# A change to a kernel

A Trainium2 kernel in Tile for eight cores. Each change is traced through the code before it is run; then its result is given, and at the end why.

## The reference

~~~python
import numpy as np
import jax
import jax.numpy as jnp
def _softmax(x, axis=-1):
    return jax.nn.softmax(x, axis=axis)
def _gelu(x):
    return jax.nn.gelu(x, approximate=True)
def _silu(x):
    return jax.nn.silu(x)
def _sigmoid(x):
    return jax.nn.sigmoid(x)
def _layernorm(x, axis=-1, eps=1e-05):
    m = jnp.mean(x, axis=axis, keepdims=True)
    v = jnp.var(x, axis=axis, keepdims=True)
    return (x - m) / jnp.sqrt(v + eps)
def _scatter_add(tgt, idx, src, axis=0):
    return tgt.at[idx].add(src)
def _segment_sum(src, seg, n):
    return jax.ops.segment_sum(src, seg, n)
kernel_name = 'mk_adaln_d1_jaxref_r8_66064e'
def setup_float32(seed: int=0):
    np.random.seed(seed)
    _w = jnp.asarray
    def _L0_attn_setup():
        import jax, jax.numpy as jnp
        import numpy as np
        H = 16
        def _split_heads(t):
            B, N, D = t.shape
            return t.reshape(B, N, H, D // H).transpose(0, 2, 1, 3)
        key = jax.random.key(0)
        ks = jax.random.split(key, 9)
        B, N, D = (4, 512, 128)
        mk = lambda k, shape: jax.random.normal(k, shape, dtype=jnp.float32) * 0.02
        return {'x': jax.random.normal(ks[0], (B, N, D), dtype=jnp.float32), 'Wq': mk(ks[1], (D, D)), 'bq': mk(ks[2], (D,)), 'Wk': mk(ks[3], (D, D)), 'bk': mk(ks[4], (D,)), 'Wv': mk(ks[5], (D, D)), 'bv': mk(ks[6], (D,)), 'Wo': mk(ks[7], (D, D)), 'bo': mk(ks[8], (D,))}
    _L0_attn_in = _L0_attn_setup()
    def _L0_ffn_setup():
        import jax, jax.numpy as jnp
        import numpy as np
        D = 128
        E = 8
        K = 2
        DF = 512
        B, S = (2, 256)
        EPS_LN = 1e-05
        EPS_TOPK = 1e-08
        def _xavier(key, shape, fan_in, fan_out, dtype=jnp.float32):
            bound = float(np.sqrt(6.0 / (fan_in + fan_out)))
            return jax.random.uniform(key, shape, dtype, -bound, bound)
        key = jax.random.key(0)
        kx, kg, k1, k2 = jax.random.split(key, 4)
        return {'x': jax.random.normal(kx, (B, S, D), jnp.float32), 'gamma': jnp.ones((D,), jnp.float32), 'beta': jnp.zeros((D,), jnp.float32), 'Wg': _xavier(kg, (E, D), D, E), 'bg': jnp.zeros((E,), jnp.float32), 'W1': _xavier(k1, (E, DF, D), D, DF), 'b1': jnp.zeros((E, DF), jnp.float32), 'W2': _xavier(k2, (E, D, DF), DF, D), 'b2': jnp.zeros((E, D), jnp.float32)}
    _L0_ffn_in = _L0_ffn_setup()
    _L0_c = _w((lambda *s: np.random.randn(*s).astype(np.float32) * 0.05)(8, 128))
    _L0_wmod = _w((lambda *s: np.random.randn(*s).astype(np.float32) * 0.05)(128, 6 * 128) * 128 ** (-0.5))
    _d = {'L0_attn_x': _L0_attn_in['x'], 'L0_attn_Wq': _L0_attn_in['Wq'], 'L0_attn_bq': _L0_attn_in['bq'], 'L0_attn_Wk': _L0_attn_in['Wk'], 'L0_attn_bk': _L0_attn_in['bk'], 'L0_attn_Wv': _L0_attn_in['Wv'], 'L0_attn_bv': _L0_attn_in['bv'], 'L0_attn_Wo': _L0_attn_in['Wo'], 'L0_attn_bo': _L0_attn_in['bo'], 'L0_ffn_gamma': _L0_ffn_in['gamma'], 'L0_ffn_beta': _L0_ffn_in['beta'], 'L0_ffn_Wg': _L0_ffn_in['Wg'], 'L0_ffn_bg': _L0_ffn_in['bg'], 'L0_ffn_W1': _L0_ffn_in['W1'], 'L0_ffn_b1': _L0_ffn_in['b1'], 'L0_ffn_W2': _L0_ffn_in['W2'], 'L0_ffn_b2': _L0_ffn_in['b2'], 'L0_c': _L0_c, 'L0_wmod': _L0_wmod}
    _x0 = _d['L0_attn_x']
    _d['L0_attn_x'] = jax.random.normal(jax.random.fold_in(jax.random.key(0), 1), (8, 512, 128), dtype=_x0.dtype)
    del _x0
    return _d
def reference_float32(L0_attn_x, L0_attn_Wq, L0_attn_bq, L0_attn_Wk, L0_attn_bk, L0_attn_Wv, L0_attn_bv, L0_attn_Wo, L0_attn_bo, L0_ffn_gamma, L0_ffn_beta, L0_ffn_Wg, L0_ffn_bg, L0_ffn_W1, L0_ffn_b1, L0_ffn_W2, L0_ffn_b2, L0_c, L0_wmod):
    def _L0_attn_ref(x, Wq, bq, Wk, bk, Wv, bv, Wo, bo):
        import jax, jax.numpy as jnp
        import numpy as np
        H = 16
        def _split_heads(t):
            B, N, D = t.shape
            return t.reshape(B, N, H, D // H).transpose(0, 2, 1, 3)
        B, N, D = x.shape
        d_head = D // H
        s = (d_head ** 0.5) ** (-0.25)
        q = _split_heads(x @ Wq + bq)
        _ = x @ Wk + bk
        v = _split_heads(x @ Wv + bv)
        q = jax.nn.softmax(q, axis=-1) * s
        k = jax.nn.softmax(q, axis=-2) * s
        ctx = jnp.einsum('bhnd,bhne->bhde', k, v)
        attn = jnp.einsum('bhnd,bhde->bhne', q, ctx)
        attn = attn.transpose(0, 2, 1, 3).reshape(B, N, D)
        return attn @ Wo + bo
    def _L0_ffn_ref(x, gamma, beta, Wg, bg, W1, b1, W2, b2):
        import jax, jax.numpy as jnp
        import numpy as np
        D = 128
        E = 8
        K = 2
        DF = 512
        B, S = (2, 256)
        EPS_LN = 1e-05
        EPS_TOPK = 1e-08
        def _xavier(key, shape, fan_in, fan_out, dtype=jnp.float32):
            bound = float(np.sqrt(6.0 / (fan_in + fan_out)))
            return jax.random.uniform(key, shape, dtype, -bound, bound)
        b, s, d = x.shape
        mu = jnp.mean(x, axis=-1, keepdims=True)
        var = jnp.mean((x - mu) ** 2, axis=-1, keepdims=True)
        xn = (x - mu) / jnp.sqrt(var + EPS_LN) * gamma + beta
        xf = xn.reshape(-1, d)
        logits = xf @ Wg.T + bg
        probs = jax.nn.softmax(logits, axis=-1)
        tp, ti = jax.lax.top_k(probs, K)
        tp = tp / (jnp.sum(tp, axis=-1, keepdims=True) + EPS_TOPK)
        w = jnp.sum(jax.nn.one_hot(ti, E, dtype=xf.dtype) * tp[..., None], axis=1)
        h = jax.nn.gelu(jnp.einsum('td,efd->tef', xf, W1) + b1, approximate=False)
        y = jnp.einsum('tef,edf->ted', h, W2) + b2
        out = jnp.einsum('ted,te->td', y, w)
        return x + out.reshape(b, s, d)
    x = L0_attn_x
    mod = (_silu(L0_c) @ L0_wmod).reshape(L0_c.shape[0], 6, 1, -1)
    sa, ca, ga, sb, cb, gb = (mod[:, 0], mod[:, 1], mod[:, 2], mod[:, 3], mod[:, 4], mod[:, 5])
    ga = (2 * (ga >= 0) - 1) * jnp.maximum(jnp.abs(ga), 0.25)
    gb = (2 * (gb >= 0) - 1) * jnp.maximum(jnp.abs(gb), 0.25)
    h = _layernorm(x, axis=-1) * (1 + ca) + sa
    x = x + ga * _L0_attn_ref(h, L0_attn_Wq, L0_attn_bq, L0_attn_Wk, L0_attn_bk, L0_attn_Wv, L0_attn_bv, L0_attn_Wo, L0_attn_bo)
    h = _layernorm(x, axis=-1) * (1 + cb) + sb
    x = x + gb * _L0_ffn_ref(h, L0_ffn_gamma, L0_ffn_beta, L0_ffn_Wg, L0_ffn_bg, L0_ffn_W1, L0_ffn_b1, L0_ffn_W2, L0_ffn_b2)
    return x
_drawn_inputs = setup_float32
def setup_float32(seed=0):
    import zlib
    import numpy as np
    out = dict(_drawn_inputs(seed))
    spreads = {'L0_ffn_gamma': (1.0, 0.2),
     'L0_ffn_beta': (0.0, 0.307),
     'L0_ffn_bg': (0.0, 0.529),
     'L0_ffn_b1': (0.0, 0.526),
     'L0_ffn_b2': (0.0, 0.432)}
    factors = {'L0_attn_Wq': 8.0,
     'L0_attn_bq': 8.0,
     'L0_attn_Wv': 8.0,
     'L0_attn_bv': 8.0,
     'L0_attn_Wo': 8.0,
     'L0_attn_bo': 8.0}
    for name, (base, spread) in spreads.items():
        noise = np.random.default_rng([zlib.crc32(name.encode()), seed]).standard_normal(out[name].shape)
        drawn = base * np.exp(spread * noise) if base else spread * noise
        out[name] = jnp.asarray(drawn.astype(out[name].dtype))
    for name, factor in factors.items():
        out[name] = (out[name] * factor).astype(out[name].dtype)
    return out
def setup_inputs():
    return {k: jnp.asarray(v).astype(jnp.bfloat16) for k, v in setup_float32(0).items()}
def reference(**inputs):
    out = reference_float32(**{k: v.astype(jnp.float32) for k, v in inputs.items()})
    return jax.tree.map(lambda v: v.astype(jnp.bfloat16), out)
~~~

## The kernel

This version passes the check below.

~~~python
import contextlib
from concourse import mybir
F32 = mybir.dt.float32
BF = mybir.dt.bfloat16
ALU = mybir.AluOpType
ACT = mybir.ActivationFunctionType
AX = mybir.AxisListType
ET = mybir.EngineType
def input_shard_spec():
    ax = ("core_a", "core_b", "hbm")
    return {"L0_attn_x": (ax, None, None), "L0_c": (ax, None)}
def kernel(tc, ins, outs):
    nc = tc.nc
    with contextlib.ExitStack() as ctx:
        ctx.enter_context(tc.manual_schedule(engines={ET.Activation, ET.PE, ET.DVE, ET.Pool, ET.SP}))
        _body(tc, nc, ins, outs[0], ctx)
def _body(tc, nc, ins, out, ctx):
    V, S, G, T, SP = nc.vector, nc.scalar, nc.gpsimd, nc.tensor, nc.sync
    P, J, D, H, E, DF = 128, 4, 128, 16, 8, 512
    s = float((8 ** 0.5) ** (-0.25))
    cp = ctx.enter_context(tc.tile_pool(name="const", bufs=1))
    wp = ctx.enter_context(tc.tile_pool(name="work", bufs=1))
    gp = ctx.enter_context(tc.tile_pool(name="gel", bufs=7))
    ph = ctx.enter_context(tc.psum_pool(name="ph", bufs=3))
    pt = ctx.enter_context(tc.psum_pool(name="pt", bufs=2))
    py = ctx.enter_context(tc.psum_pool(name="py", bufs=3))
    def c(shape, dt, name):
        return cp.tile(shape, dt, name=name)
    def w_(shape, dt, name):
        return wp.tile(shape, dt, name=name)
    S.preload_act_table_set("natural_log_exp_and_others")
    x = c([P, J, D], BF, "x")
    SP.dma_start(out=x[:], in_=ins["L0_attn_x"][0].rearrange("(p j) d -> p j d", p=P))
    ccol = c([P, 1], BF, "ccol")
    gam = c([P, 2], BF, "gam")
    wmod = c([P, 6, D], BF, "wmod")
    wqv = c([P, 2, D], BF, "wqv")
    b1 = c([1, E * DF], BF, "b1")
    with nc.allow_non_contiguous_dma(reason="128 element columns"):
        S.dma_start(out=ccol[:], in_=ins["L0_c"].rearrange("o d -> d o"))
        S.dma_start(out=wmod[:], in_=ins["L0_wmod"].rearrange("d (k f) -> d k f", k=6))
        SP.dma_start(out=wqv[:, 0, :], in_=ins["L0_attn_Wq"][:, :])
        SP.dma_start(out=wqv[:, 1, :], in_=ins["L0_attn_Wv"][:, :])
        SP.dma_start(out=gam[:, 0:1], in_=ins["L0_ffn_gamma"].rearrange("(d o) -> d o", o=1))
        SP.dma_start(out=gam[:, 1:2], in_=ins["L0_ffn_beta"].rearrange("(d o) -> d o", o=1))
        SP.dma_start(out=b1[:], in_=ins["L0_ffn_b1"].rearrange("(o e) f -> o (e f)", o=1))
    w1t = c([P, 1, E * DF], BF, "w1t")
    SP.dma_start_transpose(out=w1t[:], in_=ins["L0_ffn_W1"].rearrange("e f d -> (e f) d"))
    wo = c([P, D], BF, "wo")
    SP.dma_start(out=wo[:], in_=ins["L0_attn_Wo"][:, :])
    bo = c([1, D], BF, "bo")
    SP.dma_start(out=bo[:], in_=ins["L0_attn_bo"][None, :])
    wg = c([E, D], BF, "wg")
    SP.dma_start(out=wg[:], in_=ins["L0_ffn_Wg"][:, :])
    bg = c([1, E], BF, "bg")
    SP.dma_start(out=bg[:], in_=ins["L0_ffn_bg"][None, :])
    b2 = c([E, D], BF, "b2")
    SP.dma_start(out=b2[:], in_=ins["L0_ffn_b2"][:, :])
    w2t = c([P, 4, E * D], BF, "w2t")
    SP.dma_start_transpose(out=w2t[:], in_=ins["L0_ffn_W2"].rearrange("e d f -> (e d) f"))
    bqv = c([P, 2, D], BF, "bqv")
    G.memset(bqv[:], 0.0)
    G.dma_start(out=bqv[0:1, 0, :], in_=ins["L0_attn_bq"][None, :])
    G.dma_start(out=bqv[0:1, 1, :], in_=ins["L0_attn_bv"][None, :])
    ident = c([P, P], BF, "ident")
    G.memset(ident[:], 0.0)
    G.affine_select(out=ident[:], in_=ident[:], compare_op=ALU.not_equal, fill=1.0, base=0,
                    pattern=[[-1, P]], channel_multiplier=1)
    drop = c([P, P], BF, "drop")
    G.affine_select(out=drop[:], in_=ident[:], compare_op=ALU.not_equal, fill=-1.0, base=-127,
                    pattern=[[0, P]], channel_multiplier=1)
    mask = c([P, H, 8], BF, "mask")
    G.memset(mask[:], s * s)
    G.affine_select(out=mask[:], in_=mask[:], compare_op=ALU.is_ge, fill=0.0, base=0,
                    pattern=[[-8, H], [0, 8]], channel_multiplier=1)
    G.affine_select(out=mask[:], in_=mask[:], compare_op=ALU.is_ge, fill=0.0, base=7,
                    pattern=[[8, H], [0, 8]], channel_multiplier=-1)
    half = c([P, 64], F32, "half")
    G.memset(half[:], -0.5)
    ones = c([P, P], BF, "ones")
    V.memset(ones[:], 1.0)
    negs = c([P, P], BF, "negs")
    V.memset(negs[:], -1.0)
    epst = c([P, 1], F32, "epst")
    V.memset(epst[:], 1e-5)
    elast = c([1, P], BF, "elast")
    V.memset(elast[:], 0.0)
    V.memset(elast[:, P - 1:P], 1.0)
    xn3 = w_([P, J, D], BF, "xn3")
    V.memset(xn3[:, :, D - 1:D], 1.0)
    def warm(n):
        dps = py.tile([P, 4, P], F32, name="dps", tag="y")
        for _ in range(n):
            T.matmul(dps[:], lhsT=ones[:], rhs=ones[:].unsqueeze(1).to_broadcast([P, 4, P]), start=True, stop=True)
    def rstd_act(var_ap, n, name):
        ln = w_([P, n], F32, name + "ln")
        S.activation(out=ln[:], in_=var_ap, func=ACT.Ln, bias=epst[:])
        r = w_([P, n], F32, name + "rs")
        S.activation(out=r[:], in_=ln[:], func=ACT.Exp, scale=-0.5)
        return r
    def rstd_of(var_ap, n, name):
        r = w_([P, n], F32, name + "rs")
        G.tensor_scalar_add(r[:], var_ap, 1e-5)
        G.tensor_tensor(out=r[:], in0=r[:], in1=half[:, 0:n], op=ALU.pow)
        return r
    st1 = w_([P, J, 6], F32, "st1")
    mv1 = w_([P, J, 2], F32, "mv1")
    xn1 = w_([P, J, D], BF, "xn1")
    h1t = w_([P, J, P], BF, "h1t")
    en = w_([P, 1], F32, "en")
    S.activation(out=en[:], in_=ccol[:], func=ACT.Exp, scale=-1.0)
    V.bn_stats(out=st1[:, 0, :], in_=x[:, 0, :])
    V.bn_stats(out=st1[:, 1, :], in_=x[:, 1, :])
    V.tensor_scalar_add(en[:], en[:], 1.0)
    V.bn_aggr(out=mv1[:, 0, :], in_=st1[:, 0, :])
    V.bn_aggr(out=mv1[:, 1, :], in_=st1[:, 1, :])
    V.reciprocal(en[:], en[:])
    V.bn_stats(out=st1[:, 2, :], in_=x[:, 2, :])
    sil = w_([P, 1], F32, "sil")
    V.tensor_tensor(out=sil[:], in0=en[:], in1=ccol[:], op=ALU.mult)
    V.bn_stats(out=st1[:, 3, :], in_=x[:, 3, :])
    shl = w_([P, 2], BF, "shl")
    V.tensor_copy(out=shl[:, 0:1], in_=sil[:])
    V.bn_aggr(out=mv1[:, 2, :], in_=st1[:, 2, :])
    V.bn_aggr(out=mv1[:, 3, :], in_=st1[:, 3, :])
    V.tensor_tensor(out=shl[:, 1:2], in0=sil[:], in1=shl[:, 0:1], op=ALU.subtract)
    r1 = [rstd_act(mv1[:, 2 * h:2 * h + 2, 1], 2, "l1%d" % h) for h in range(2)]
    warm(8)
    mcol_ps = pt.tile([P, 2], F32, name="mcol_ps", tag="t")
    for k in range(2):
        for i in range(2):
            T.matmul(mcol_ps[:, k:k + 1], lhsT=wmod[:, k, :], rhs=shl[:, i:i + 1], start=(i == 0), stop=(i == 1))
    def ln1(hf):
        h1_ps = pt.tile([P, 2, P], BF, name="h1_ps", tag="t")
        for i, j in enumerate((2 * hf, 2 * hf + 1)):
            V.tensor_scalar(out=xn1[:, j, :], in0=x[:, j, :], scalar1=mv1[:, j, 0:1], scalar2=r1[hf][:, i:i + 1],
                            op0=ALU.subtract, op1=ALU.mult)
            T.transpose(h1_ps[:, i, :], xn1[:, j, :], ident[:])
        return h1_ps
    h1a = ln1(0)
    mcol = w_([P, 2], F32, "mcol")
    V.tensor_copy(out=mcol[:, 0:1], in_=mcol_ps[:, 0:1])
    V.tensor_scalar_add(mcol[:, 1:2], mcol_ps[:, 1:2], 1.0)
    h1b = ln1(1)
    V.tensor_scalar(out=h1t[:, 0:2, :], in0=h1a[:], scalar1=mcol[:, 1:2], scalar2=mcol[:, 0:1],
                    op0=ALU.mult, op1=ALU.add)
    S.activation(out=h1t[:, 2:4, :], in_=h1b[:], func=ACT.Identity, scale=mcol[:, 1:2], bias=mcol[:, 0:1])
    q_ps = []
    for hf in range(2):
        qp = ph.tile([P, 2, 2, D], F32, name="qp", tag="h")
        q_ps.append(qp)
        T.matmul(qp[:], lhsT=ones[:], rhs=bqv[:].unsqueeze(1).to_broadcast([P, 2, 2, D]), start=True, stop=False)
    for hf in range(2):
        for i in range(2):
            T.matmul(q_ps[hf][:, i], lhsT=h1t[:, 2 * hf + i, :], rhs=wqv[:], start=False, stop=(i == 1))
    sbc = w_([P, 2, P], BF, "sbc")
    for i in range(2):
        V.tensor_copy(out=sbc[:, i, :], in_=shl[:, i:i + 1].to_broadcast([P, P]))
    gamf = c([P, 2], F32, "gamf")
    V.tensor_copy(out=gamf[:], in_=gam[:])
    R = c([P, P], BF, "R")
    V.tensor_scalar_mul(R[:], drop[:], gamf[:, 0:1])
    V.tensor_copy(out=R[:, P - 1:P], in_=gam[:, 1:2])
    w1f = c([P, E, DF], BF, "w1f")
    def fold_w1(ex):
        fp = ph.tile([P, DF], F32, name="fp", tag="h")
        T.matmul(fp[:], lhsT=R[:], rhs=w1t[:, 0, ex * DF:(ex + 1) * DF], start=True, stop=False)
        T.matmul(fp[:], lhsT=elast[:], rhs=b1[:, ex * DF:(ex + 1) * DF], start=False, stop=True)
        S.copy(out=w1f[:, ex, :], in_=fp[:])
    mrow_ps = py.tile([P, 4, D], F32, name="mrow_ps", tag="y")
    for i in range(2):
        T.matmul(mrow_ps[:], lhsT=sbc[:, i, :], rhs=wmod[:, 2:6, :], start=(i == 0), stop=(i == 1))
    warm(1)
    v = w_([P, J, D], BF, "v")
    qs = w_([P, J, H, 8], BF, "qs")
    qt = w_([P, J, P], BF, "qt")
    mneg = w_([P, 2], F32, "mneg")
    mr = c([P, 4, D], F32, "mr")
    qmax = w_([P, J, H], F32, "qmax")
    qd = w_([P, J, H, 8], F32, "qd")
    e = w_([P, J, H, 8], BF, "e")
    es = w_([P, J, H], F32, "es")
    hs = [slice(0, 2), slice(2, 4)]
    B4 = [P, 2, H, 8]
    for hf in range(2):
        q5 = q_ps[hf][:, :, 0, :].rearrange("p j (h c) -> p j h c", c=8)
        V.tensor_reduce(out=qmax[:, hs[hf]], in_=q5, axis=AX.X, op=ALU.max)
    for hf in range(2):
        q5 = q_ps[hf][:, :, 0, :].rearrange("p j (h c) -> p j h c", c=8)
        V.tensor_tensor(out=qd[:, hs[hf]], in0=q5, in1=qmax[:, hs[hf]].unsqueeze(3).to_broadcast(B4), op=ALU.subtract)
        if hf == 0:
            S.copy(out=mr[:, 0, :], in_=mrow_ps[:, 0, :])
        S.activation(out=e[:, hs[hf]], in_=qd[:, hs[hf]], func=ACT.Exp)
    for hf in range(2):
        S.copy(out=v[:, hs[hf], :], in_=q_ps[hf][:, :, 1, :])
    S.copy(out=mr[:, 1:4, :], in_=mrow_ps[:, 1:4, :])
    qsf = qs[:].rearrange("p j h c -> p j (h c)")
    V.tensor_reduce(out=es[:, hs[0]], in_=e[:, hs[0]], axis=AX.X, op=ALU.add)
    V.reciprocal(es[:, hs[0]], es[:, hs[0]])
    V.tensor_reduce(out=es[:, hs[1]], in_=e[:, hs[1]], axis=AX.X, op=ALU.add)
    V.tensor_tensor(out=qs[:, hs[0]], in0=e[:, hs[0]], in1=es[:, hs[0]].unsqueeze(3).to_broadcast(B4), op=ALU.mult)
    V.reciprocal(es[:, hs[1]], es[:, hs[1]])
    V.tensor_tensor(out=qs[:, hs[1]], in0=e[:, hs[1]], in1=es[:, hs[1]].unsqueeze(3).to_broadcast(B4), op=ALU.mult)
    fold_w1(0)
    warm(2)
    wgt_ps = pt.tile([P, E], BF, name="wgt_ps", tag="t")
    T.transpose(wgt_ps[:], wg[:], ident[0:E, 0:E])
    wgt = c([P, E], BF, "wgt")
    S.copy(out=wgt[:], in_=wgt_ps[:])
    wgf_ps = pt.tile([P, E], F32, name="wgf_ps", tag="t")
    T.matmul(wgf_ps[:], lhsT=R[:], rhs=wgt[:], start=True, stop=False)
    T.matmul(wgf_ps[:], lhsT=elast[:], rhs=bg[:], start=False, stop=True)
    wghl = c([P, 2, E], BF, "wghl")
    S.copy(out=wghl[:, 0, :], in_=wgf_ps[:])
    wgf = c([P, E], F32, "wgf")
    S.copy(out=wgf[:], in_=wgf_ps[:])
    fold_w1(1)
    kin_ps = py.tile([P, J, D], F32, name="kin_ps", tag="y")
    qtps = []
    for hf in range(2):
        qtp = pt.tile([P, 2, P], BF, name="qtp", tag="t")
        for i in range(2):
            T.transpose(qtp[:, i, :], qsf[:, 2 * hf + i, :], ident[:])
        V.tensor_reduce(out=mneg[:, hf:hf + 1], in_=qtp[:], axis=AX.XY, op=ALU.max)
        qtps.append(qtp)
        if hf == 0:
            fold_w1(2)
    T.matmul(kin_ps[:], lhsT=ident[:], rhs=qsf, start=True, stop=False)
    fold_w1(3)
    gt = c([P, 4, D], F32, "gt")
    gates = c([P, 2, D], F32, "gates")
    wog = c([P, D], BF, "wog")
    bog = c([P, D], BF, "bog")
    G.memset(bog[:], 0.0)
    def gate(i, k):
        g = mr[:, k, :]
        G.tensor_scalar(out=gt[:, 2 + i, :], in0=g, scalar1=0.0, scalar2=2.0, op0=ALU.is_ge, op1=ALU.mult)
        G.tensor_scalar_add(gt[:, 2 + i, :], gt[:, 2 + i, :], -1.0)
        G.tensor_tensor(out=gt[:, i, :], in0=gt[:, 2 + i, :], in1=g, op=ALU.mult)
        G.tensor_scalar_max(gt[:, i, :], gt[:, i, :], 0.25)
        G.tensor_tensor(out=gates[:, i, :], in0=gt[:, 2 + i, :], in1=gt[:, i, :], op=ALU.mult)
    gate(0, 0)
    G.tensor_tensor(out=wog[:], in0=wo[:], in1=gates[:, 0, :], op=ALU.mult)
    G.tensor_tensor(out=bog[0:1, :], in0=bo[:], in1=gates[0:1, 0, :], op=ALU.mult)
    G.tensor_scalar_add(mr[:, 2, :], mr[:, 2, :], 1.0)
    gate(1, 3)
    G.tensor_tensor(out=wghl[:, 1, :], in0=wgf[:], in1=wghl[:, 0, :], op=ALU.subtract)
    mbc = w_([P, P], BF, "mbc")
    V.scalar_tensor_tensor(out=mbc[:], in0=mneg[:, 0:1].to_broadcast([P, P]), scalar=mneg[:, 1:2], in1=negs[:],
                           op0=ALU.max, op1=ALU.mult)
    T.matmul(kin_ps[:], lhsT=mbc[:], rhs=ident[:].unsqueeze(1).to_broadcast([P, J, D]), start=False, stop=True)
    ek = w_([P, J, D], BF, "ek")
    S.activation(out=ek[:], in_=kin_ps[:], func=ACT.Exp, scale=s)
    for hf in range(2):
        S.copy(out=qt[:, hs[hf], :], in_=qtps[hf][:])
    warm(2)
    x1_ps = []
    for hf in range(2):
        xp = py.tile([P, 2, D], F32, name="xp", tag="y")
        x1_ps.append(xp)
        T.matmul(xp[:], lhsT=ident[:], rhs=x[:, hs[hf], :], start=True, stop=False)
        T.matmul(xp[:], lhsT=ones[:], rhs=bog[:].unsqueeze(1).to_broadcast([P, 2, D]), start=False, stop=False)
        if hf == 0:
            ct_ps = ph.tile([P, P], F32, name="ct_ps", tag="h")
            sum_ps = pt.tile([P, 1], F32, name="sum_ps", tag="t")
            for j in range(J):
                T.matmul(ct_ps[:], lhsT=v[:, j, :], rhs=ek[:, j, :], start=(j == 0), stop=(j == J - 1))
            for j in range(J):
                T.matmul(sum_ps[:], lhsT=ek[:, j, :], rhs=ones[:, 0:1], start=(j == 0), stop=(j == J - 1))
    fold_w1(4)
    ct = w_([P, P], BF, "ct")
    V.tensor_tensor(out=ct[:], in0=ct_ps[:], in1=mask[:].rearrange("p h c -> p (h c)"), op=ALU.mult)
    rk = w_([P, 1], F32, "rk")
    V.reciprocal(rk[:], sum_ps[:])
    m_ps = ph.tile([P, D], F32, name="m_ps", tag="h")
    T.matmul(m_ps[:], lhsT=ct[:], rhs=wog[:], start=True, stop=True)
    fold_w1(5)
    mm = w_([P, D], BF, "mm")
    V.tensor_scalar_mul(mm[:], m_ps[:], rk[:])
    for j in range(J):
        T.matmul(x1_ps[j // 2][:, j % 2, :], lhsT=qt[:, j, :], rhs=mm[:], start=False, stop=(j % 2 == 1))
    warm(2)
    st2 = w_([P, J, 6], F32, "st2")
    mv2 = w_([P, J, 2], F32, "mv2")
    st3 = w_([P, J, 6], F32, "st3")
    mv3 = w_([P, J, 2], F32, "mv3")
    t1 = w_([P, J, D], F32, "t1")
    h2 = w_([P, J, D], F32, "h2")
    x1s = w_([P, J, D], F32, "x1s")
    xft = w_([P, J, P], BF, "xft")
    def X1(j):
        return x1_ps[j // 2][:, j % 2, :]
    def bn(j, st, mv, src):
        V.bn_stats(out=st[:, j, :], in_=src)
    def T1(j):
        V.scalar_tensor_tensor(out=t1[:, j, :], in0=X1(j), scalar=mv2[:, j, 0:1], in1=mr[:, 2, :],
                               op0=ALU.subtract, op1=ALU.mult)
    def H2(j):
        V.scalar_tensor_tensor(out=h2[:, j, :], in0=t1[:, j, :], scalar=r2[j], in1=mr[:, 1, :],
                               op0=ALU.mult, op1=ALU.add)
    def XN3(j):
        V.tensor_scalar(out=xn3[:, j, 0:D - 1], in0=h2[:, j, 0:D - 1], scalar1=mv3[:, j, 0:1],
                        scalar2=r3[j], op0=ALU.subtract, op1=ALU.mult)
    def AG(j, mv, st):
        V.bn_aggr(out=mv[:, j, :], in_=st[:, j, :])
    r2 = [None] * J
    r3 = [None] * J
    def R2(j, f):
        r = f(mv2[:, j:j + 2, 1], 2, "r2%d" % j)
        r2[j], r2[j + 1] = r[:, 0:1], r[:, 1:2]
    def R3(j, n, f):
        r = f(mv3[:, j:j + n, 1], n, "r3%d" % j)
        for k in range(n):
            r3[j + k] = r[:, k:k + 1]
    def B2(j):
        bn(j, st2, mv2, X1(j))
    def B3(j):
        bn(j, st3, mv3, h2[:, j, :])
    def XFT(j, eng=None):
        xf_ps = pt.tile([P, P], BF, name="xf_ps", tag="t")
        T.transpose(xf_ps[:], xn3[:, j, :], ident[:])
        if eng is V:
            V.tensor_copy(out=xft[:, j, :], in_=xf_ps[:])
        else:
            S.copy(out=xft[:, j, :], in_=xf_ps[:])
    B2(0)
    B2(1)
    AG(0, mv2, st2)
    AG(1, mv2, st2)
    R2(0, rstd_act)
    T1(0)
    B2(2)
    B2(3)
    S.copy(out=x1s[:, 0:2, :], in_=x1_ps[0][:])
    H2(0)
    AG(2, mv2, st2)
    B3(0)
    AG(3, mv2, st2)
    R2(2, rstd_of)
    AG(0, mv3, st3)
    fold_w1(6)
    R3(0, 1, rstd_act)
    S.preload_act_table(ACT.Gelu)
    warm(4)
    T1(1)
    H2(1)
    XN3(0)
    B3(1)
    XFT(0, V)
    AG(1, mv3, st3)
    R3(1, 1, rstd_of)
    w2g = c([P, 4, 2, D], BF, "w2g")
    w2v = w2t[:].rearrange("p f (e d) -> p f e d", e=E)
    late = [lambda: T1(2), lambda: XN3(1)]
    later = [lambda: T1(3), lambda: H2(2), lambda: H2(3), lambda: B3(2), lambda: B3(3),
             lambda: (AG(2, mv3, st3), AG(3, mv3, st3), R3(2, 2, rstd_of))]
    def weave(steps, other):
        for k, st in enumerate(steps):
            st()
            if other and k in (4, 6):
                other.pop(0)()
    w = w_([P, J, E], F32, "w")
    mine = w_([P, J, D], BF, "mine")
    def logits(j, n):
        lg = pt.tile([P, n, E], F32, name="lg_ps", tag="t")
        for i in range(n):
            for k in range(2):
                T.matmul(lg[:, i, :], lhsT=xft[:, j + i, :], rhs=wghl[:, k, :], start=(k == 0), stop=(k == 1))
        return lg
    def gating(hf, n, lg):
        h = slice(hf, hf + n)
        n3 = [P, n, E]
        t8, ld, sel, th, dn, pe = [w_(n3, F32, "%s%d" % (k, hf)) for k in ("t8", "ld", "sel", "th", "dn", "pe")]
        zs = w_([P, n, 2], F32, "zs%d" % hf)
        den = w_([P, n], F32, "den%d" % hf)
        return [
            lambda: [V.max(out=t8[:, i, :], in_=lg[:, i, :]) for i in range(n)],
            lambda: (V.tensor_tensor(out=ld[:], in0=lg[:], in1=t8[:, :, 0:1].to_broadcast(n3), op=ALU.subtract),
                     S.activation(out=th[:], in_=ld[:], func=ACT.Tanh, scale=0.5)),
            lambda: V.tensor_tensor(out=sel[:], in0=lg[:], in1=t8[:, :, 1:2].to_broadcast(n3), op=ALU.is_ge),
            lambda: V.tensor_scalar(out=dn[:], in0=th[:], scalar1=-1.0, scalar2=1.0, op0=ALU.mult, op1=ALU.add),
            lambda: V.reciprocal(dn[:], dn[:]),
            lambda: V.scalar_tensor_tensor(out=pe[:], in0=th[:], scalar=1.0, in1=dn[:], op0=ALU.add, op1=ALU.mult),
            lambda: V.tensor_reduce(out=zs[:, :, 0], in_=pe[:], axis=AX.X, op=ALU.add),
            lambda: V.tensor_tensor(out=pe[:], in0=pe[:], in1=sel[:], op=ALU.mult),
            lambda: V.tensor_reduce(out=zs[:, :, 1], in_=pe[:], axis=AX.X, op=ALU.add),
            lambda: V.scalar_tensor_tensor(out=den[:], in0=zs[:, :, 0], scalar=1e-8, in1=zs[:, :, 1], op0=ALU.mult,
                                           op1=ALU.add),
            lambda: V.reciprocal(den[:], den[:]),
            lambda: V.tensor_tensor(out=w[:, h, :], in0=pe[:], in1=den[:].unsqueeze(2).to_broadcast(n3), op=ALU.mult),
        ]
    def bias2(j, n):
        wb = w_([P, n, E], BF, "wb%d" % j)
        V.tensor_copy(out=wb[:], in_=w[:, j:j + n, :])
        wt_ps = pt.tile([E, n, P], BF, name="wt_ps", tag="t")
        for i in range(n):
            T.transpose(wt_ps[:, i, :], wb[:, i, :], ident[:])
        wt = w_([E, n, P], BF, "wt%d" % j)
        V.tensor_copy(out=wt[:], in_=wt_ps[:])
        return wt
    def bias2_add(j, n, wt):
        ab_ps = pt.tile([P, n, D], F32, name="ab_ps", tag="t")
        for i in range(n):
            T.matmul(ab_ps[:, i, :], lhsT=wt[:, i, :], rhs=b2[:], start=True, stop=True)
        V.tensor_tensor(out=h2[:, j:j + n, :], in0=ab_ps[:], in1=h2[:, j:j + n, :], op=ALU.add)
        for i in range(n):
            resid(j + i)
    gs = {}
    acc = w_([P, J, D], F32, "acc")
    def up(n):
        j, ex = divmod(n, E)
        hps = ph.tile([P, 4, P], F32, name="hps", tag="h")
        for f in range(4):
            T.matmul(hps[:, f, :], lhsT=w1f[:, ex, f * P:(f + 1) * P], rhs=xft[:, j, :], start=True, stop=True)
        gs[n] = gp.tile([P, 4, P], BF, name="g")
        S.activation(out=gs[n][:], in_=hps[:], func=ACT.Gelu)
    def down(n):
        j, ex = divmod(n, E)
        last = j == J - 1
        yps = py.tile([P, D], F32, name="yps", tag="y")
        for f in range(4):
            T.matmul(yps[:], lhsT=gs[n][:, f, :],
                     rhs=w2g[:, f, ex - E + 2, :] if last and ex >= E - 2 else w2v[:, f, ex, :],
                     start=(f == 0), stop=(f == 3))
        if ex == 0:
            V.tensor_scalar_mul(acc[:, j, :], yps[:], w[:, j, 0:1])
        else:
            dst = mine if last and ex == E - 1 else acc
            V.scalar_tensor_tensor(out=dst[:, j, :], in0=yps[:], scalar=w[:, j, ex:ex + 1], in1=acc[:, j, :],
                                   op0=ALU.mult, op1=ALU.add)
        if last and ex == E - 3:
            V.tensor_tensor(out=acc[:, j, :], in0=acc[:, j, :], in1=gates[:, 1, :], op=ALU.mult)
            V.tensor_tensor(out=acc[:, j, :], in0=acc[:, j, :], in1=x1s[:, j, :], op=ALU.add)
        if not last and ex == E - 1:
            G.tensor_tensor(out=acc[:, j, :], in0=acc[:, j, :], in1=gates[:, 1, :], op=ALU.mult)
            G.tensor_tensor(out=mine[:, j, :], in0=acc[:, j, :], in1=x1s[:, j, :], op=ALU.add)
    def resid(j):
        G.tensor_tensor(out=h2[:, j, :], in0=h2[:, j, :], in1=gates[:, 1, :], op=ALU.mult)
        G.tensor_tensor(out=x1s[:, j, :], in0=x1s[:, j, :], in1=h2[:, j, :], op=ALU.add)
    N = J * E
    LOOK = 4
    every = [w_([P, 8, D], BF, "every%d" % j) for j in range(J)]
    dq = []
    def run(k):
        for _ in range(k):
            if dq:
                dq.pop(0)()
    wts = {}
    for n in range(N + LOOK):
        if n == 1:
            fold_w1(7)
            S.copy(out=x1s[:, 2:4, :], in_=x1_ps[1][:])
        if n == 5:
            XFT(1)
        if n == 12:
            XFT(2)
            XFT(3)
        if n < N:
            up(n)
        if n == 0:
            weave(gating(0, 1, logits(0, 1)), late)
        if n == 5:
            dq += later
        if n == 6:
            dq += gating(1, 1, logits(1, 1))
        if n == 11:
            dq += [lambda: XN3(2), lambda: XN3(3)]
            run(99)
        if n == 13:
            dq += gating(2, 2, logits(2, 2))
        if n == 14:
            for k in range(2):
                G.tensor_tensor(out=w2g[:, :, k, :], in0=w2v[:, :, E - 2 + k, :],
                                in1=gates[:, 1, :].unsqueeze(1).to_broadcast([P, 4, D]), op=ALU.mult)
        if n == 19:
            run(99)
        for k, j, cnt in ((9, 0, 1), (14, 1, 1), (22, 2, 2)):
            if n == k:
                wts[j] = bias2(j, cnt)
            if n == k + 2:
                bias2_add(j, cnt, wts[j])
        if n >= LOOK:
            down(n - LOOK)
            run(3 if n < 11 else 2)
    with tc.collective(replica_groups=[list(range(8))], shared_outs=[t[:] for t in every], sems=J) as cc:
        for j in range(J):
            cc.remote_dma_broadcast_einops(every[j][:], mine[:, j, :], remote_sem=cc.sems[j], repeat="R p f -> S p R f")
            cc.wait_inc(cc.sems[j], 16, acquire=[every[j][:]])
    ov = out.rearrange("r (p j) d -> p j r d", p=P)
    for j in range(J):
        SP.dma_start(out=ov[:, j], in_=every[j][:])
~~~

## The check

Each version is built for the chip and then run in the instruction-level simulator with its race detector on. The run must end, and the outputs must be finite and agree with the reference within bounds. A version can fail by a data race, a semaphore race, a deadlock, NaN or inf, wrong values, a read of memory that it has not written, or a refusal by the build. The simulator fills memory that was never written with NaN and refuses most reads of bytes that still belong to an earlier tile. Tile gives a tile its slot at its first write; tiles of one tag take their slots in the order in which the code first writes them, while other ready work may be reordered; a deadlock over slots is found when the kernel is built.

## Change 1, to the kernel above

~~~diff
--- before.py
+++ after.py
@@ -35,7 +35,10 @@
     gam = c([P, 2], BF, "gam")
     wmod = c([P, 6, D], BF, "wmod")
     wqv = c([P, 2, D], BF, "wqv")
-    b1 = c([1, E * DF], BF, "b1")
+    b1z = c([P, E * DF // 2], F32, "b1z")
+    G.memset(b1z[:, 1024:], 0.0)
+    V.memset(b1z[:, 0:1024], 0.0)
+    b1 = b1z[:].bitcast(BF)
     with nc.allow_non_contiguous_dma(reason="128 element columns"):
         S.dma_start(out=ccol[:], in_=ins["L0_c"].rearrange("o d -> d o"))
         S.dma_start(out=wmod[:], in_=ins["L0_wmod"].rearrange("d (k f) -> d k f", k=6))
@@ -43,7 +46,7 @@
         SP.dma_start(out=wqv[:, 1, :], in_=ins["L0_attn_Wv"][:, :])
         SP.dma_start(out=gam[:, 0:1], in_=ins["L0_ffn_gamma"].rearrange("(d o) -> d o", o=1))
         SP.dma_start(out=gam[:, 1:2], in_=ins["L0_ffn_beta"].rearrange("(d o) -> d o", o=1))
-        SP.dma_start(out=b1[:], in_=ins["L0_ffn_b1"].rearrange("(o e) f -> o (e f)", o=1))
+        SP.dma_start(out=b1[0:1, :], in_=ins["L0_ffn_b1"].rearrange("(o e) f -> o (e f)", o=1))
     w1t = c([P, 1, E * DF], BF, "w1t")
     SP.dma_start_transpose(out=w1t[:], in_=ins["L0_ffn_W1"].rearrange("e f d -> (e f) d"))
     wo = c([P, D], BF, "wo")
@@ -52,8 +55,9 @@
     SP.dma_start(out=bo[:], in_=ins["L0_attn_bo"][None, :])
     wg = c([E, D], BF, "wg")
     SP.dma_start(out=wg[:], in_=ins["L0_ffn_Wg"][:, :])
-    bg = c([1, E], BF, "bg")
-    SP.dma_start(out=bg[:], in_=ins["L0_ffn_bg"][None, :])
+    bg = c([P, E], BF, "bg")
+    V.memset(bg[:], 0.0)
+    SP.dma_start(out=bg[0:1, :], in_=ins["L0_ffn_bg"][None, :])
     b2 = c([E, D], BF, "b2")
     SP.dma_start(out=b2[:], in_=ins["L0_ffn_b2"][:, :])
     w2t = c([P, 4, E * D], BF, "w2t")
@@ -83,9 +87,9 @@
     V.memset(negs[:], -1.0)
     epst = c([P, 1], F32, "epst")
     V.memset(epst[:], 1e-5)
-    elast = c([1, P], BF, "elast")
+    elast = c([P, P], BF, "elast")
     V.memset(elast[:], 0.0)
-    V.memset(elast[:, P - 1:P], 1.0)
+    V.memset(elast[0:1, P - 1:P], 1.0)
     xn3 = w_([P, J, D], BF, "xn3")
     V.memset(xn3[:, :, D - 1:D], 1.0)
     def warm(n):
@@ -162,11 +166,13 @@
     V.tensor_scalar_mul(R[:], drop[:], gamf[:, 0:1])
     V.tensor_copy(out=R[:, P - 1:P], in_=gam[:, 1:2])
     w1f = c([P, E, DF], BF, "w1f")
-    def fold_w1(ex):
-        fp = ph.tile([P, DF], F32, name="fp", tag="h")
-        T.matmul(fp[:], lhsT=R[:], rhs=w1t[:, 0, ex * DF:(ex + 1) * DF], start=True, stop=False)
-        T.matmul(fp[:], lhsT=elast[:], rhs=b1[:, ex * DF:(ex + 1) * DF], start=False, stop=True)
-        S.copy(out=w1f[:, ex, :], in_=fp[:])
+    fps = {}
+    def fold_pe(ex):
+        fps[ex] = ph.tile([P, DF], F32, name="fp", tag="h")
+        T.matmul(fps[ex][:], lhsT=R[:], rhs=w1t[:, 0, ex * DF:(ex + 1) * DF], start=True, stop=False)
+        T.matmul(fps[ex][:], lhsT=elast[:], rhs=b1[:, ex * DF:(ex + 1) * DF], start=False, stop=True)
+    def fold_ev(ex):
+        S.copy(out=w1f[:, ex, :], in_=fps[ex][:])
     mrow_ps = py.tile([P, 4, D], F32, name="mrow_ps", tag="y")
     for i in range(2):
         T.matmul(mrow_ps[:], lhsT=sbc[:, i, :], rhs=wmod[:, 2:6, :], start=(i == 0), stop=(i == 1))
@@ -201,20 +207,10 @@
     V.tensor_tensor(out=qs[:, hs[0]], in0=e[:, hs[0]], in1=es[:, hs[0]].unsqueeze(3).to_broadcast(B4), op=ALU.mult)
     V.reciprocal(es[:, hs[1]], es[:, hs[1]])
     V.tensor_tensor(out=qs[:, hs[1]], in0=e[:, hs[1]], in1=es[:, hs[1]].unsqueeze(3).to_broadcast(B4), op=ALU.mult)
-    fold_w1(0)
-    warm(2)
-    wgt_ps = pt.tile([P, E], BF, name="wgt_ps", tag="t")
-    T.transpose(wgt_ps[:], wg[:], ident[0:E, 0:E])
-    wgt = c([P, E], BF, "wgt")
-    S.copy(out=wgt[:], in_=wgt_ps[:])
-    wgf_ps = pt.tile([P, E], F32, name="wgf_ps", tag="t")
-    T.matmul(wgf_ps[:], lhsT=R[:], rhs=wgt[:], start=True, stop=False)
-    T.matmul(wgf_ps[:], lhsT=elast[:], rhs=bg[:], start=False, stop=True)
-    wghl = c([P, 2, E], BF, "wghl")
-    S.copy(out=wghl[:, 0, :], in_=wgf_ps[:])
-    wgf = c([P, E], F32, "wgf")
-    S.copy(out=wgf[:], in_=wgf_ps[:])
-    fold_w1(1)
+    fold_pe(0)
+    fold_ev(0)
+    fold_pe(1)
+    fold_ev(1)
     kin_ps = py.tile([P, J, D], F32, name="kin_ps", tag="y")
     qtps = []
     for hf in range(2):
@@ -224,9 +220,10 @@
         V.tensor_reduce(out=mneg[:, hf:hf + 1], in_=qtp[:], axis=AX.XY, op=ALU.max)
         qtps.append(qtp)
         if hf == 0:
-            fold_w1(2)
+            fold_pe(2)
+            fold_ev(2)
     T.matmul(kin_ps[:], lhsT=ident[:], rhs=qsf, start=True, stop=False)
-    fold_w1(3)
+    fold_pe(3)
     gt = c([P, 4, D], F32, "gt")
     gates = c([P, 2, D], F32, "gates")
     wog = c([P, D], BF, "wog")
@@ -244,7 +241,6 @@
     G.tensor_tensor(out=bog[0:1, :], in0=bo[:], in1=gates[0:1, 0, :], op=ALU.mult)
     G.tensor_scalar_add(mr[:, 2, :], mr[:, 2, :], 1.0)
     gate(1, 3)
-    G.tensor_tensor(out=wghl[:, 1, :], in0=wgf[:], in1=wghl[:, 0, :], op=ALU.subtract)
     mbc = w_([P, P], BF, "mbc")
     V.scalar_tensor_tensor(out=mbc[:], in0=mneg[:, 0:1].to_broadcast([P, P]), scalar=mneg[:, 1:2], in1=negs[:],
                            op0=ALU.max, op1=ALU.mult)
@@ -253,33 +249,46 @@
     S.activation(out=ek[:], in_=kin_ps[:], func=ACT.Exp, scale=s)
     for hf in range(2):
         S.copy(out=qt[:, hs[hf], :], in_=qtps[hf][:])
-    warm(2)
+    wgt_ps = pt.tile([P, E], BF, name="wgt_ps", tag="t")
+    T.transpose(wgt_ps[:], wg[:], ident[0:E, 0:E])
+    wgt = c([P, E], BF, "wgt")
+    S.copy(out=wgt[:], in_=wgt_ps[:])
+    fold_ev(3)
+    warm(1)
     x1_ps = []
     for hf in range(2):
         xp = py.tile([P, 2, D], F32, name="xp", tag="y")
         x1_ps.append(xp)
         T.matmul(xp[:], lhsT=ident[:], rhs=x[:, hs[hf], :], start=True, stop=False)
         T.matmul(xp[:], lhsT=ones[:], rhs=bog[:].unsqueeze(1).to_broadcast([P, 2, D]), start=False, stop=False)
-        if hf == 0:
-            ct_ps = ph.tile([P, P], F32, name="ct_ps", tag="h")
-            sum_ps = pt.tile([P, 1], F32, name="sum_ps", tag="t")
-            for j in range(J):
-                T.matmul(ct_ps[:], lhsT=v[:, j, :], rhs=ek[:, j, :], start=(j == 0), stop=(j == J - 1))
-            for j in range(J):
-                T.matmul(sum_ps[:], lhsT=ek[:, j, :], rhs=ones[:, 0:1], start=(j == 0), stop=(j == J - 1))
-    fold_w1(4)
+    ct_ps = ph.tile([P, P], F32, name="ct_ps", tag="h")
+    sum_ps = pt.tile([P, 1], F32, name="sum_ps", tag="t")
+    for j in range(J):
+        T.matmul(ct_ps[:], lhsT=v[:, j, :], rhs=ek[:, j, :], start=(j == 0), stop=(j == J - 1))
+    for j in range(J):
+        T.matmul(sum_ps[:], lhsT=ek[:, j, :], rhs=ones[:, 0:1], start=(j == 0), stop=(j == J - 1))
     ct = w_([P, P], BF, "ct")
     V.tensor_tensor(out=ct[:], in0=ct_ps[:], in1=mask[:].rearrange("p h c -> p (h c)"), op=ALU.mult)
     rk = w_([P, 1], F32, "rk")
     V.reciprocal(rk[:], sum_ps[:])
     m_ps = ph.tile([P, D], F32, name="m_ps", tag="h")
     T.matmul(m_ps[:], lhsT=ct[:], rhs=wog[:], start=True, stop=True)
-    fold_w1(5)
     mm = w_([P, D], BF, "mm")
     V.tensor_scalar_mul(mm[:], m_ps[:], rk[:])
     for j in range(J):
         T.matmul(x1_ps[j // 2][:, j % 2, :], lhsT=qt[:, j, :], rhs=mm[:], start=False, stop=(j % 2 == 1))
-    warm(2)
+    wgf_ps = pt.tile([P, E], F32, name="wgf_ps", tag="t")
+    T.matmul(wgf_ps[:], lhsT=R[:], rhs=wgt[:], start=True, stop=False)
+    T.matmul(wgf_ps[:], lhsT=elast[:], rhs=bg[:], start=False, stop=True)
+    wghl = c([P, 2, E], BF, "wghl")
+    S.copy(out=wghl[:, 0, :], in_=wgf_ps[:])
+    wgf = c([P, E], F32, "wgf")
+    S.copy(out=wgf[:], in_=wgf_ps[:])
+    G.tensor_tensor(out=wghl[:, 1, :], in0=wgf[:], in1=wghl[:, 0, :], op=ALU.subtract)
+    fold_pe(4)
+    fold_pe(5)
+    fold_pe(6)
+    fold_ev(4)
     st2 = w_([P, J, 6], F32, "st2")
     mv2 = w_([P, J, 2], F32, "mv2")
     st3 = w_([P, J, 6], F32, "st3")
@@ -331,17 +340,17 @@
     T1(0)
     B2(2)
     B2(3)
-    S.copy(out=x1s[:, 0:2, :], in_=x1_ps[0][:])
+    fold_ev(5)
+    fold_ev(6)
     H2(0)
     AG(2, mv2, st2)
     B3(0)
     AG(3, mv2, st2)
     R2(2, rstd_of)
     AG(0, mv3, st3)
-    fold_w1(6)
     R3(0, 1, rstd_act)
     S.preload_act_table(ACT.Gelu)
-    warm(4)
+    warm(2)
     T1(1)
     H2(1)
     XN3(0)
@@ -351,13 +360,12 @@
     R3(1, 1, rstd_of)
     w2g = c([P, 4, 2, D], BF, "w2g")
     w2v = w2t[:].rearrange("p f (e d) -> p f e d", e=E)
-    late = [lambda: T1(2), lambda: XN3(1)]
-    later = [lambda: T1(3), lambda: H2(2), lambda: H2(3), lambda: B3(2), lambda: B3(3),
-             lambda: (AG(2, mv3, st3), AG(3, mv3, st3), R3(2, 2, rstd_of))]
+    late = [lambda: T1(2), lambda: T1(3), lambda: H2(2), lambda: H2(3), lambda: B3(2), lambda: XN3(1), lambda: B3(3),
+            lambda: (AG(2, mv3, st3), AG(3, mv3, st3), R3(2, 2, rstd_of))]
     def weave(steps, other):
         for k, st in enumerate(steps):
             st()
-            if other and k in (4, 6):
+            if other and k >= 2:
                 other.pop(0)()
     w = w_([P, J, E], F32, "w")
     mine = w_([P, J, D], BF, "mine")
@@ -431,9 +439,9 @@
         if last and ex == E - 3:
             V.tensor_tensor(out=acc[:, j, :], in0=acc[:, j, :], in1=gates[:, 1, :], op=ALU.mult)
             V.tensor_tensor(out=acc[:, j, :], in0=acc[:, j, :], in1=x1s[:, j, :], op=ALU.add)
-        if not last and ex == E - 1:
-            G.tensor_tensor(out=acc[:, j, :], in0=acc[:, j, :], in1=gates[:, 1, :], op=ALU.mult)
-            G.tensor_tensor(out=mine[:, j, :], in0=acc[:, j, :], in1=x1s[:, j, :], op=ALU.add)
+    def finish(j):
+        G.tensor_tensor(out=acc[:, j, :], in0=acc[:, j, :], in1=gates[:, 1, :], op=ALU.mult)
+        G.tensor_tensor(out=mine[:, j, :], in0=acc[:, j, :], in1=x1s[:, j, :], op=ALU.add)
     def resid(j):
         G.tensor_tensor(out=h2[:, j, :], in0=h2[:, j, :], in1=gates[:, 1, :], op=ALU.mult)
         G.tensor_tensor(out=x1s[:, j, :], in0=x1s[:, j, :], in1=h2[:, j, :], op=ALU.add)
@@ -448,40 +456,40 @@
     wts = {}
     for n in range(N + LOOK):
         if n == 1:
-            fold_w1(7)
-            S.copy(out=x1s[:, 2:4, :], in_=x1_ps[1][:])
-        if n == 5:
+            fold_pe(7)
+        if n == 4:
             XFT(1)
-        if n == 12:
+        if n == 7:
+            XN3(2)
+            XN3(3)
             XFT(2)
             XFT(3)
         if n < N:
             up(n)
         if n == 0:
             weave(gating(0, 1, logits(0, 1)), late)
-        if n == 5:
-            dq += later
-        if n == 6:
-            dq += gating(1, 1, logits(1, 1))
-        if n == 11:
-            dq += [lambda: XN3(2), lambda: XN3(3)]
-            run(99)
-        if n == 13:
-            dq += gating(2, 2, logits(2, 2))
+            S.copy(out=x1s[:, 0:2, :], in_=x1_ps[0][:])
+        if n == 1:
+            S.copy(out=x1s[:, 2:4, :], in_=x1_ps[1][:])
+            fold_ev(7)
+        if n == 8:
+            dq += gating(1, 3, logits(1, 3))
         if n == 14:
             for k in range(2):
                 G.tensor_tensor(out=w2g[:, :, k, :], in0=w2v[:, :, E - 2 + k, :],
                                 in1=gates[:, 1, :].unsqueeze(1).to_broadcast([P, 4, D]), op=ALU.mult)
-        if n == 19:
+        if n == 12:
             run(99)
-        for k, j, cnt in ((9, 0, 1), (14, 1, 1), (22, 2, 2)):
+        for k, j, cnt in ((14, 0, 2), (20, 2, 2)):
             if n == k:
                 wts[j] = bias2(j, cnt)
             if n == k + 2:
                 bias2_add(j, cnt, wts[j])
         if n >= LOOK:
             down(n - LOOK)
-            run(3 if n < 11 else 2)
+            run(3)
+        if n in (17, 20, 28):
+            finish({17: 0, 20: 1, 28: 2}[n])
     with tc.collective(replica_groups=[list(range(8))], shared_outs=[t[:] for t in every], sems=J) as cc:
         for j in range(J):
             cc.remote_dma_broadcast_einops(every[j][:], mine[:, j, :], remote_sem=cc.sems[j], repeat="R p f -> S p R f")
~~~

### Trace

1. The diff, hunk by hunk.
 - `b1` becomes a bf16 view of `b1z` [128, 2048] F32, zeroed in halves by G and V; its DMA now fills row 0.
 - `bg` becomes [128, 8], zeroed by V, with row 0 by DMA. `elast` becomes [128, 128].
 - `fold_w1` is split into `fold_pe` (tag h, PE) and `fold_ev` (S copy).
 - The `wgt`/`wgf`/`wghl` work moves later (tag t). Some `warm` calls are dropped (tag y).
 - `ct_ps` and `sum_ps` move after both `xp` tiles. Folds 4 and 5 move after the x1 matmuls, and fold 6, already behind them, moves up to join them.
 - `x1s` copies move to n=0 and n=1. `late` takes over `later`.
 - Gating for j=1..3 becomes one call; `bias2` runs at n=14 and 20; `finish` is split out at n=17, 20 and 28.

2. `b1z` shape and coverage. E*DF//2 = 2048 F32 columns are 8192 bytes, which is 4096 bf16. The old [1, 4096] bf16 tile already reserved 8192 bytes on every partition, so space does not grow. `G.memset(b1z[:, 1024:], 0.0)` and `V.memset(b1z[:, 0:1024], 0.0)` cover all columns. `b1[0:1, :]` is 4096 bf16, matching the "(o e) f -> o (e f)" source. The slice `b1[:, ex*512:(ex+1)*512]` ends at 4096 for ex=7.

3. Is the row-0 DMA ordered behind the memsets? They are traced first, on the same tile, and Tile adds write-after-write waits. The view comes from `b1z[:]`, so it names the same tensor. How the tracker handles a bitcast is not printed, but nothing in the lines detaches it. The SP queue only waits for two memsets that depend on nothing, so no cycle arises.

4. Contraction over 128 rows. `elast` is fully zeroed, then `elast[0:1, P-1:P]` is set to 1.0. The product is b1 row 0 delivered to output row 127, plus 127 rows of 0 times 0. If rows 1..127 were unwritten, the matmuls would read memory that was never written; `V.memset(bg[:], 0.0)` and the two `b1z` memsets are complete. Values equal the old K=1 product.

5. Tag h, three slots, in first-write order: qp0=0, qp1=1, fp0=2, fp1=3, fp2=4, fp3=5, ct=6, m=7, fp4=8, fp5=9, fp6=10, hps0=11, fp7=12, hps1=13, hps2=14, hps3=15. Each is sure of a free slot once the tile three earlier and those before it are released.
 - ct needs fp1: `fold_ev(1)` is issued earlier on S. m needs fp2: `fold_ev(2)` is earlier.
 - For fp4 that tile is fp3: `fold_ev(3)` on S follows `ek`, the `qt` copies and the `wgt` copy. Does any of those wait for fp4? `ek` needs kin, and `wgt` needs its transpose; both are ahead of fp4 on PE.
 - fp5 needs ct, read by V's mask multiply. fp6 needs m, read by V for `mm`.
 - hps0 needs `fold_ev(4)`, fp7 needs `fold_ev(5)`, hps1 needs `fold_ev(6)`; all precede Gelu 0 on S.
 - hps2 needs Gelu 0; hps3 needs Gelu 1, issued at n=1 ahead of `fold_ev(7)`. No cycle.

6. Tag t, two slots: mcol, h1a, h1b, qtp0, qtp1, wgt, sum, wgf, xf0, lg0, xf1, xf2, xf3, lg1, wt, ab, wt, ab.
 - wgt needs qtp0: V's `mneg` reduce and S's `qt` copy, which waits only for `ek`. sum needs qtp1, likewise. wgf needs wgt, copied by S.
 - xf0 needs sum (V reciprocal). lg0 needs wgf, read by two S copies before `fold_ev(4)`.
 - xf2 at n=7 needs lg0, whose readers are in the n=0 weave. lg1 at n=8 needs xf2, copied by S at n=7.
 - ab at n=16 needs lg1, finished by n=11 (step 9).

7. Tag y, three slots: dps, mrow, dps, kin, dps, xp0, xp1, dps, yps0, yps1, yps2. The second-last dps before xp0 needs mrow, read by the earlier `mr` copies. kin is released by `ek`, on S earlier than anything awaiting xp1. The readers of xp0 end with `T1(1)` and the `x1s[:, 0:2]` copy at n=0, before yps0 (n=4). Those of xp1 end with `T1(2)`, `T1(3)` in the weave and the copy at n=1, before yps1 (n=5). Releases all precede the claims.

8. Does the weave drain `late`? Twelve steps with k>=2 give ten pops; `late` has eight entries. `T1(3)` precedes `H2(3)`, `H2(2)` precedes `B3(2)`, both `B3` precede the AG/R3 entry. `XN3(1)` uses `r3[1]`, set by `R3(1, 1, rstd_of)` earlier. `r2[2]`, `r2[3]` come from `R2(2, rstd_of)`. Thus `XN3(2)` and `XN3(3)` at n=7 find `r3[2]`, `r3[3]` assigned.

9. `dq`: at n=8 twelve steps enter; `run(3)` at n=8, 9, 10, 11 runs 3, 6, 9, 12. The last writes `w[:, 1:4, :]`. `down(8)`, the first reader of `w[:, 1, :]`, is at n=12. The margin is sufficient. `logits(1, 3)` reads xft 1, 2, 3, made at n=4 and n=7; `up(8)` also needs xft 1. The three logit groups in one bank each finish k=0,1 before the next starts, so a later group's bit clear harms no open sum.

10. Bias and finish. `bias2(0, 2)` at n=14 reads `w[:, 0:2]`, complete. `bias2_add` at n=16 changes `h2[:, 0:2]`, after `XN3(0)` and `XN3(1)`. `finish(0)` at n=17 follows `down(7)` (n=11) and `resid(0)` (n=16). `finish(1)` at n=20 follows `down(15)` (n=19). `finish(2)` at n=28 follows `down(23)` (n=27) and `resid(2)` (n=22). j=3 adds `x1s` in `down(29)` at n=33, after `resid(3)`. Each `mine` row is written once.

11. Moved `wghl`: S writes `wghl[:, 0]` and `wgf`, G then writes `wghl[:, 1]`. G next runs `rstd_of`; PE reaches the wgf matmuls after the x1 work, whose G inputs, such as `wog` and `bog`, are earlier. First reader is `logits(0, 1)`. No loop among G, PE and S.

12. Shared PSUM banks: the `x1s` copies on S and `T1`/`B2` reads on V touch `x1_ps` banks. A VectorE read with a ScalarE read can collide, by the Trainium skill's PSUM page. Both name the same tile, and Tile serialises same-bank pairs of two engines, so the move only changes which one goes first. In the x1 accumulation, ct and sum have other banks, so the open `xp` groups keep their bits.

13. Names and legality: gating names use suffixes 0 and 1, `wb`/`wt` use 0 and 2, all unique. No call to `fold_w1` or `later` remains. Moved G operations use SBUF only. Preloaded Exp/Ln work still ends before the Gelu preload.

14. Weighing: no slot cycle, unwritten read or early read of `w` follows from the lines. The riskiest new access is the row-0 DMA through the bitcast `b1` after memsets on two engines; `b1 = b1z[:].bitcast(BF)` keeps it on the same tracked tile. The forecast is a pass.

Verdict before the run: it passes the check (chance of passing: 86 in 100).

### Result

The version passed the check.

## Why change 1 passed

A near version gave wrong values:

~~~text
AssertionError: relative error 1.269925e-01 > 2e-2
assert 0.12699253848641148 < 0.02
~~~

From that version to this one (the hunks that bear on the fault; 5 others are left out):

~~~diff
--- before.py
+++ after.py
@@ -439,7 +440,7 @@
             V.tensor_tensor(out=acc[:, j, :], in0=acc[:, j, :], in1=gates[:, 1, :], op=ALU.mult)
             V.tensor_tensor(out=acc[:, j, :], in0=acc[:, j, :], in1=x1s[:, j, :], op=ALU.add)
-        if not last and ex == E - 1:
-            G.tensor_tensor(out=acc[:, j, :], in0=acc[:, j, :], in1=gates[:, 1, :], op=ALU.mult)
-            G.tensor_tensor(out=mine[:, j, :], in0=acc[:, j, :], in1=x1s[:, j, :], op=ALU.add)
+    def finish(j):
+        G.tensor_tensor(out=acc[:, j, :], in0=acc[:, j, :], in1=gates[:, 1, :], op=ALU.mult)
+        G.tensor_tensor(out=mine[:, j, :], in0=acc[:, j, :], in1=x1s[:, j, :], op=ALU.add)
     def resid(j):
         G.tensor_tensor(out=h2[:, j, :], in0=h2[:, j, :], in1=gates[:, 1, :], op=ALU.mult)
@@ -488,4 +489,6 @@
             down(n - LOOK)
             run(3)
+        if n in (17, 20, 28):
+            finish({17: 0, 20: 1, 28: 2}[n])
     with tc.collective(replica_groups=[list(range(8))], shared_outs=[t[:] for t in every], sems=J) as cc:
         for j in range(J):
~~~

The easiest break is the order of `resid(0)` and the last sum for row group 0. `resid(j)` adds the gated `h2` and bias into `x1s[:, j, :]`, and `mine[:, j, :]` must read `x1s` after that. This change moves the bias step for j=0 from n=9 to n=14, so `bias2_add(0, 2, ...)` and `resid(0)` come at n=16, while `down(7)` stays at n=11.

`finish({17: 0, 20: 1, 28: 2}[n])` puts the sum for j=0 at n=17, after `resid(0)`. The near version kept both G instructions inside `down`, under `if not last and ex == E - 1:`. There j=0 read `x1s` at n=11 and missed the gated `h2` and bias. For j=1 and j=2 that placement still holds: n=19 after n=16, and n=27 after n=22.

So one row group of four would be finite but short of a term, which fits "relative error 1.269925e-01 > 2e-2"; the message names no row. In the first kernel the same lines were safe because `bias2_add` for j=0 ran at n=11 ahead of `down(7)`.

The deciding rule is that Tile keeps conflicting accesses in the order in which the code traces them, so a read traced before the update correctly gets the old value. The five other hunks between the two versions are not printed; the printed ones leave the trips of the bias step as they stand in this version.

On a chip. No chip run of this version is shown, and a pass in the simulator leaves that open.

The trace in hindsight. The forecast was right. Step 10 decided it: it placed `resid(0)` at n=16 and `finish(0)` at n=17, with `down(7)` at n=11, which is exactly the order the near version lacked. Step 14 nevertheless named the bitcast DMA as the riskiest access.

Step 7 is false in "The second-last dps before xp0 needs mrow". With three slots the order is dps, mrow, dps, kin, dps, xp0, so the second-last dps before xp0 is only the third tile and has a slot without waiting for mrow.

Step 3 rested on a guess about how a bitcast view is tracked. The pass settles that for the simulator only.

To carry over. When a late addend such as a bias or residual is rescheduled in an unrolled loop, recount for each row group the trip that updates the buffer and the trip that reads it. A dependency tracker preserves the traced order even when that order gives the old value.
